# A change to a kernel

A Trainium2 kernel in Tile for eight cores. Each change is traced through the code before it is run; then its result is given, and at the end why.

## The inputs

From the reference program:

~~~python
kernel_name = 'mk_cond_resid_d2_seqx_r2_f672d7'
_drawn_inputs = setup_float32
def setup_float32(seed: int=0):
    np.random.seed(seed)
    _w = jnp.asarray
    def _rec_inputs():
        import jax
        import jax.numpy as jnp
        _rk = jax.random.key(0)
        x = -0.000125 + 0.9999 * jax.random.normal(jax.random.fold_in(_rk, 1), (16, 512, 512), jnp.float32)
        _lenS = 512 - jax.random.randint(jax.random.fold_in(_rk, 7), (16,), 0, max(1, 512 // 4) + 1, jnp.int32)
        _lenS2 = 512 - jax.random.randint(jax.random.fold_in(_rk, 8), (16,), 0, max(1, 512 // 4) + 1, jnp.int32)
        cond_1024 = -0.00493535 + 1.00056 * jax.random.normal(jax.random.fold_in(_rk, 11), (16, 512), jnp.float32)
        return (x, cond_1024)
    x, cond_1024 = _rec_inputs()
    def _L0_cond_setup():
        import jax, jax.numpy as jnp
        import numpy as np
        import math
        N, T, D, H = (64, 256, 512, 512)
        key = jax.random.key(0)
        k1, k2, k3, k4 = jax.random.split(key, 4)
        x = jax.random.normal(k1, (N, T, D), dtype=jnp.float32)
        h0 = jax.random.normal(k2, (N, H), dtype=jnp.float32)
        Wx = jax.random.normal(k3, (D, 4 * H), dtype=jnp.float32) / math.sqrt(D)
        Wh = jax.random.normal(k4, (H, 4 * H), dtype=jnp.float32) / math.sqrt(H)
        b = jnp.zeros((4 * H,), dtype=jnp.float32)
        return {'x': x, 'h0': h0, 'Wx': Wx, 'Wh': Wh, 'b': b}
    _L0_cond_all = _L0_cond_setup()
    _L0_cond_in = {k: v for k, v in _L0_cond_all.items() if k in ('Wx', 'Wh', 'b')}
    del _L0_cond_all
    def _L1_cond_setup():
        import jax, jax.numpy as jnp
        import numpy as np
        N, T, D, H = (128, 256, 512, 512)
        key = jax.random.key(0)
        k1, k2, k3, k4 = jax.random.split(key, 4)
        x = jax.random.normal(k1, (N, T, D), dtype=jnp.float32)
        h0 = jax.random.normal(k2, (N, H), dtype=jnp.float32)
        Wx = jax.random.normal(k3, (D, H), dtype=jnp.float32) / np.sqrt(D)
        Wh = jax.random.normal(k4, (H, H), dtype=jnp.float32) / np.sqrt(H)
        b = jnp.zeros((H,), dtype=jnp.float32)
        return {'x': x, 'h0': h0, 'Wx': Wx, 'Wh': Wh, 'b': b}
    _L1_cond_all = _L1_cond_setup()
    _L1_cond_in = {k: v for k, v in _L1_cond_all.items() if k in ('Wx', 'Wh', 'b')}
    del _L1_cond_all
    return {'x': x, 'cond_1024': cond_1024, 'L0_cond_Wx': _L0_cond_in['Wx'], 'L0_cond_Wh': _L0_cond_in['Wh'], 'L0_cond_b': _L0_cond_in['b'], 'L1_cond_Wx': _L1_cond_in['Wx'], 'L1_cond_Wh': _L1_cond_in['Wh'], 'L1_cond_b': _L1_cond_in['b']}
def setup_float32(seed=0):
    import zlib
    import numpy as np
    out = dict(_drawn_inputs(seed))
    spreads = {'L0_cond_b': (0.0, 0.1), 'L1_cond_b': (0.0, 0.1)}
    factors = {}
    for name, (base, spread) in spreads.items():
        noise = np.random.default_rng([zlib.crc32(name.encode()), seed]).standard_normal(out[name].shape)
        drawn = base * np.exp(spread * noise) if base else spread * noise
        out[name] = jnp.asarray(drawn.astype(out[name].dtype))
    for name, factor in factors.items():
        out[name] = (out[name] * factor).astype(out[name].dtype)
    return out
def setup_inputs():
    return {k: jnp.asarray(v).astype(jnp.bfloat16) for k, v in setup_float32(0).items()}
~~~

## The kernel

This version passes the check below.

~~~python
import concourse.bass as bass
import concourse.tile as tile
from concourse import mybir
from concourse.kernels.custom_comms.operand import get_peer_info
from concourse.libnrt import ArmIdentity
from concourse.masks import make_identity
AF = mybir.ActivationFunctionType
ALU = mybir.AluOpType
BF = mybir.dt.bfloat16
F32 = mybir.dt.float32
NB = 4
T = 512
XB = 32
NXB = T // XB
GROUPS = [32] * 14 + [16] * 3 + [8, 4, 4]
START = [sum(GROUPS[:i]) for i in range(len(GROUPS))]
NG = len(GROUPS)
PIECES = [(n,) for n in GROUPS[:-1]] + [(2, 1, 1)]
TAIL = sum(n <= 8 for n in GROUPS)
XCHUNKS = [(1, 4), (4, 8), (8, 12), (12, 16)]
ORDER = [
    ("B", 0, 3, 0), ("g", 3, 1, 0), ("g", 3, 2, 0), ("f", 3, 3, 0), ("g", 3, 3, 0), ("B", 0, 2, 0), ("f", 3, 2, 0),
    ("B", 0, 1, 0), ("f", 3, 1, 0), ("g", 2, 3, 0), ("g", 2, 2, 0), ("f", 2, 2, 0), ("g", 2, 1, 0), ("f", 1, 1, 0),
    ("B", 0, 0, 0), ("f", 1, 2, 0), ("f", 3, 0, 0), ("f", 2, 3, 0), ("f", 2, 1, 0), ("A", 0, 0, 0), ("f", 1, 3, 0),
    ("f", 0, 3, 0), ("g", 0, 2, 0), ("f", 0, 2, 0), ("g", 0, 3, 0), ("g", 1, 3, 0), ("g", 0, 1, 0), ("g", 1, 2, 0),
    ("f", 1, 0, 0), ("f", 0, 1, 0), ("f", 0, 0, 0), ("g", 1, 1, 0), ("f", 2, 0, 0), ("o", 0, 3, 0), ("o", 2, 3, 0),
    ("o", 1, 3, 0), ("o", 3, 3, 0), ("g", 3, 0, 0), ("o", 1, 2, 0), ("g", 2, 0, 0), ("g", 0, 0, 0), ("g", 1, 0, 0),
    ("o", 3, 2, 0), ("o", 0, 2, 0), ("o", 2, 2, 0), ("o", 3, 1, 0), ("o", 1, 1, 0), ("o", 0, 0, 0), ("o", 2, 1, 0),
    ("A", 0, 3, 1), ("o", 0, 1, 0), ("A", 0, 2, 1), ("o", 1, 0, 0), ("o", 3, 0, 0), ("A", 0, 1, 1), ("o", 2, 0, 0),
]
ACT_ORDER = [
    ("T", 1, -1), ("Ao", 1, -1), ("Ao", 0, -1), ("T", 0, -1), ("Af", 3, 0), ("Af", 2, 0), ("Ag", 3, 0),
    ("Ag", 2, 0), ("Af", 1, 0), ("Ag", 1, 0), ("Af", 0, 0), ("Ao", 3, 0), ("T", 3, 0), ("T", 2, 0),
    ("Ag", 0, 0), ("Ao", 2, 0),
]
DVE_ORDER = [
    ("S", 0, -1), ("H", 2, -1), ("H", 1, -1), ("H", 0, -1), ("M", 3, 0), ("M", 2, 0), ("S", 3, 0),
    ("S", 2, 0), ("M", 1, 0), ("M", 0, 0), ("S", 1, 0), ("H", 3, 0),
]
SLOT = {"g": 0, "i": 1, "f": 2, "o": 3}
RG = 4
COL = {"i": 0, "f": 512, "o": 1024, "g": 1536}
ARMS = 128
def input_shard_spec():
    return {
        "x": (("core_b", "hbm"), None, None),
        "cond_1024": (("core_b", "hbm"), None),
    }
class Streams:
    def __init__(self, tc, tag, engines):
        self.engines = engines
        self.sem = {e: tc.alloc_semaphore(f"{tag}_{e}") for e in engines}
        self.sems = list(self.sem.values())
        self.total = {}
        self.by = {}
        self.pos = {}
        self.ops = {e: [] for e in engines}
    def add(self, e, key, waits, fn, signal=True, sem=None, n=None):
        op = {"waits": waits, "fn": fn, "sem": None, "know": None}
        if signal:
            s = sem or self.sem[e]
            self.total[s] = self.total.get(s, 0) + 1
            self.by.setdefault(s, []).append(op)
            self.pos[key] = (s, n or self.total[s])
            op["sem"] = s
            op["n"] = n or self.total[s]
        self.ops[e].append(op)
    def reduce(self):
        at = {e: 0 for e in self.engines}
        know = {e: {} for e in self.engines}
        fired = {}
        makers = {}
        for s, ops in self.by.items():
            for op in ops:
                makers.setdefault((s, op["n"]), []).append(op)
        moved = True
        while moved:
            moved = False
            for e in self.engines:
                while at[e] < len(self.ops[e]):
                    op = self.ops[e][at[e]]
                    need = {}
                    for key in op["waits"]:
                        s, n = key[1:] if key[0] == "ext" else self.pos.get(key, (None, 0))
                        if n > 0:
                            need[s] = max(n, need.get(s, 0))
                    if any(s in self.total and fired.get(s, 0) < n for s, n in need.items()):
                        break
                    k = know[e]
                    new = {s: n for s, n in need.items() if n > k.get(s, 0)}
                    told = {}
                    for s, n in new.items():
                        for m in makers.get((s, n), []):
                            for s2, n2 in m["know"].items():
                                if s2 != s:
                                    told[s2] = max(n2, told.get(s2, 0))
                    op["need"] = [(s, n) for s, n in new.items() if told.get(s, 0) < n]
                    for s, n in list(new.items()) + list(told.items()):
                        k[s] = max(n, k.get(s, 0))
                    op["know"] = dict(k)
                    if op["sem"] is not None:
                        fired[op["sem"]] = fired.get(op["sem"], 0) + 1
                    at[e] += 1
                    moved = True
        assert all(at[e] == len(self.ops[e]) for e in self.engines), "the static orders deadlock"
    def emit(self, e):
        eng = self.engines[e]
        rank = {self.sem[o]: i for i, o in enumerate(("act", "pe", "dve"))}
        rank[self.sem[e]] = -1
        for op in self.ops[e]:
            items = sorted(op["need"], key=lambda it: rank.get(it[0], -2))
            for sem, n in items[:-1]:
                eng.wait_ge(sem, n)
            ins = op["fn"]()
            if items:
                ins.wait_op(items[-1][0], items[-1][1], "sem-ge")
            if op["sem"] is not None:
                ins.then_inc(op["sem"], 1)
def kernel(tc, ins, outs):
    nc = tc.nc
    pe, act, dve, pool, sp = nc.tensor, nc.scalar, nc.vector, nc.gpsimd, nc.sync
    out = outs[0]
    pid = nc.partition_id()
    with tc.sbuf_pool(name="sb", bufs=1) as sb, tc.psum_pool(name="ps", bufs=1) as ps, \
            tc.tile_pool(name="dram", bufs=1, space=bass.MemoryType.DRAM) as dr:
        Wh0 = sb.tile([128, 4, 2048], BF, name="Wh0")
        Wx0 = sb.tile([128, 4, 2048], BF, name="Wx0")
        Wh1 = sb.tile([128, 4, 512], BF, name="Wh1")
        Wx1 = sb.tile([128, 4, 512], BF, name="Wx1")
        ident = sb.tile([128, 128], BF, name="ident")
        ones = sb.tile([128, 128], BF, name="ones")
        b1m = sb.tile([128, 512], BF, name="b1m")
        b0r = sb.tile([16, 128], BF, name="b0r")
        b0f = sb.tile([128, 16], F32, name="b0f")
        c0r = sb.tile([NB, 512], BF, name="c0r")
        c0T = sb.tile([128, 4, NB], BF, name="c0T")
        xs0 = sb.tile([128, 512], BF, name="xs0")
        xs = sb.tile([128, NXB, 512], BF, name="xs")
        xT0 = sb.tile([128, 4, NB, XB], BF, name="xT0")
        xT = sb.tile([128, NXB, 4, NB, XB], BF, name="xT")
        xW = sb.tile([128, T, 4, 16], BF, name="xW")
        Ht = sb.tile([128, T * 16], BF, name="Ht")
        x1 = [sb.tile([128, 32, 16], BF, name=f"x1_{i}") for i in range(2)]
        h1 = [sb.tile([128, 32, 16], BF, name=f"h1_{i}") for i in range(2)]
        y = [sb.tile([128, 4, NB, 32], BF, name=f"y_{i}") for i in range(2)]
        x1t = [sb.tile([128, 16, n], BF, name=f"x1t{i}") for i, n in enumerate(GROUPS[-TAIL:])]
        h1t = [sb.tile([128, 16, n], BF, name=f"h1t{i}") for i, n in enumerate(GROUPS[-TAIL:])]
        yt = [sb.tile([(4 if g < NG - TAIL else 16) * n, 512], BF, name=f"yt{g}") for g, n in enumerate(GROUPS)]
        gath = [dr.tile([3, 4 * n, 512], BF, name=f"gath{g}") for g, n in enumerate(GROUPS[:NG - TAIL])]
        GI = [[sb.tile([128, 24], F32, name=f"GI{j}{p}") for p in range(2)] for j in range(4)]
        FO = [[sb.tile([128, 2 * NB], F32, name=f"FO{j}{p}") for p in range(2)] for j in range(4)]
        Ct = [[sb.tile([128, 12], F32, name=f"C{j}{p}") for p in range(2)] for j in range(4)]
        Tt = [[sb.tile([128, NB], F32, name=f"T{j}{p}") for p in range(2)] for j in range(4)]
        zero = sb.tile([128, 512], BF, name="zero")
        B = [ps.tile([128, 512], F32, name=f"B{i}") for i in range(8)]
        for b in range(NB):
            act.dma_start(out=xs0[b * XB:(b + 1) * XB, :], in_=ins["x"][b, 0:XB, :])
        Wx_v = ins["L0_cond_Wx"][:, :].rearrange("(k p) c -> p k c", p=128)
        Wh_v = ins["L0_cond_Wh"][:, :].rearrange("(k p) c -> p k c", p=128)
        for q in range(4):
            sp.dma_start(out=Wx0[:, q, :], in_=Wx_v[:, q, :])
        act.dma_start(out=b0r[:], in_=ins["L0_cond_b"][:].rearrange("(m p) -> m p", p=128))
        act.dma_start(out=c0r[:], in_=ins["cond_1024"][:, :])
        for q in range(4):
            sp.dma_start(out=Wh0[:, q, :], in_=Wh_v[:, q, :])
        make_identity(nc, ident[:])
        for j in range(4):
            for p in range(2):
                dve.memset(Ct[j][p][:], 0.0)
                dve.memset(GI[j][p][:], 0.0)
                dve.memset(GI[j][p][:].rearrange("p (d b three) -> p d b three", d=2, three=3)[:, 0, :, 1], 1.0)
                dve.memset(GI[j][p][:].rearrange("p (d b three) -> p d b three", d=2, three=3)[:, 1, :, 0], 1.0)
        pool.memset(ones[:], 1.0)
        pool.memset(b1m[:], 0.0)
        pool.memset(zero[:], 0.0)
        for g in range(NG):
            pool.memset(yt[g][0:4 * GROUPS[g], :], 0.0)
        pe.matmul(B[6][:, 0:16], b0r[:], ident[0:16, 0:16], start=True, stop=True)
        dve.tensor_copy(b0f[:], B[6][:, 0:16])
        dve.tensor_scalar_mul(b0f[:, 0:4], b0f[:, 0:4], 0.5)
        for k in range(4):
            pe.matmul(B[5][:, k * NB:(k + 1) * NB], c0r[:, k * 128:(k + 1) * 128], ident[0:NB, 0:NB], start=True, stop=True)
        dve.tensor_copy(c0T[:], B[5][:, 0:16].rearrange("p (k b) -> p k b", k=4))
        for k in range(4):
            pe.matmul(B[4][:, k * 128:(k + 1) * 128], xs0[:, k * 128:(k + 1) * 128], ident[:], start=True, stop=True)
        dve.tensor_copy(xT0[:].rearrange("p k b t -> p (k b t)"), B[4][:])
        def project(src, j, n):
            g = "ifog"[n // 4]
            k = n % 4
            c = COL[g] + j * 128
            return pe.matmul(B[j][:, n // 4 * 128:(n // 4 + 1) * 128], Wx0[:, k, c:c + 128],
                             src[:, k, :, :].rearrange("p b t -> p (b t)"), start=(k == 0), stop=(k == 3))
        def evacuate(eng, blk, j, gi):
            g = "ifog"[gi]
            dst = xW[:, blk * XB:(blk + 1) * XB, j, SLOT[g] * NB:(SLOT[g] + 1) * NB].rearrange("p t b -> p b t")
            src = B[j][:, gi * 128:(gi + 1) * 128].rearrange("p (b t) -> p b t", b=NB)
            bias = b0f[:, gi * 4 + j:gi * 4 + j + 1]
            half = 0.5 if g == "i" else 1.0
            if eng is act:
                return act.activation(dst, src, AF.Identity, bias=bias, scale=half)
            return dve.tensor_scalar(dst, src, half, bias, ALU.mult, ALU.add)
        for j in range(4):
            for n in range(16):
                project(xT0, j, n)
            for gi in range(4):
                evacuate(act if j % 2 == 0 else dve, 0, j, gi)
        for k in range(4):
            dve.tensor_scalar_mul(Wh0[:, k, 0:512], Wh0[:, k, 0:512], 0.5)
        l0 = Streams(tc, "l0", {"pe": pe, "act": act, "dve": dve})
        both = [tc.alloc_semaphore(f"both{j}") for j in range(4)]
        l1 = Streams(tc, "l1", {"pe": pe, "act": act, "dve": dve})
        fin = tc.alloc_semaphore("fin")
        outsem = tc.alloc_semaphore("outsem")
        sent = tc.alloc_semaphore("sent")
        zsem = tc.alloc_semaphore("zsem")
        xsem = [tc.alloc_semaphore(f"xsem{i}") for i in range(len(XCHUNKS))]
        wsem = tc.alloc_semaphore("wsem")
        xwsem = [None] + [tc.alloc_semaphore(f"xwsem{i}") for i in range(1, NXB)]
        hsem = [[tc.alloc_semaphore(f"hsem{g}_{i}") for i in range(len(PIECES[g]))] for g in range(NG)]
        gsem = [tc.alloc_semaphore(f"gsem{g}") for g in range(NG)]
        at = {}
        for k in range(ARMS):
            arm = ArmIdentity(k, n=ARMS)
            at[arm.logical] = arm.pa
        PAIR, GATHER = 8, 16
        def hid(t, k):
            if t < 0:
                return c0T[:, k, :]
            return Ht[:, t * 16 + k * NB:t * 16 + (k + 1) * NB]
        def group(m, t):
            lo = t - (t - m * RG // 8) % RG
            return max(lo, 0), min(lo + RG, T)
        left = {}
        def l0_pe(ty, k, j, t):
            m = j if ty in "gA" else 4 + j
            lo, hi = group(m, t)
            bank = B[m]
            if ty in "AB":
                if t == lo:
                    free = ("Ag", j, t - 1) if ty == "A" else ("Ao", j, t - 1)
                    s0 = 0 if ty == "A" else 2 * NB
                    arrived = [("ext", xwsem[blk], PAIR) for blk in range(lo // XB, (hi - 1) // XB + 1) if blk > 0]
                    l0.add("pe", ("A", m, t), [free] + arrived, lambda: pe.matmul(
                        bank[:, 0:(hi - lo) * 2 * NB], ident[:], xW[:, lo:hi, j, s0:s0 + 2 * NB], start=True, stop=False, skip_group_check=True), signal=False)
                return
            free = {"g": ("Ag", j, t - 1), "f": ("Ao", j, t - 1), "o": ("Af", j, t)}[ty]
            left[(ty, j, t)] = left.get((ty, j, t), 0) + 1
            last = left[(ty, j, t)] == 4
            gates = {"g": "gi", "f": "f", "o": "o"}[ty]
            for n, g in enumerate(gates):
                c = COL[g] + j * 128
                d = ((t - lo) * 2 + SLOT[g] % 2) * NB
                fin_mm = last and n == len(gates) - 1
                end = fin_mm and t == hi - 1 and ty != "f"
                l0.add("pe", ("P" + ty, j, t), [("H", k, t - 1), free], lambda d=d, c=c, end=end: pe.matmul(
                    bank[:, d:d + NB], Wh0[:, k, c:c + 128], hid(t - 1, k), start=False, stop=end, skip_group_check=True), signal=fin_mm)
        def l0_ew(kind, j, t):
            p, q = t % 2, (t + 1) % 2
            gi = GI[j][p][:]
            by3 = gi.rearrange("p (d b three) -> p d b three", d=2, three=3)
            C3 = Ct[j][p][:].rearrange("p (b three) -> p b three", three=3)[:, :, 2]
            Cp = Ct[j][q][:].rearrange("p (b three) -> p b three", three=3)[:, :, 2]
            F, O, TT = FO[j][p][:, 0:NB], FO[j][p][:, NB:2 * NB], Tt[j][p]
            dg = (t - group(j, t)[0]) * 2 * NB
            df = (t - group(4 + j, t)[0]) * 2 * NB
            if kind == "Ag":
                dst = bass.AP(gi.tensor, gi.offset + 2, [gi.ap[0], [11, 2], [3, NB]])
                l0.add("act", (kind, j, t), [("Pg", j, t)], lambda: act.activation(
                    dst, B[j][:, dg:dg + 2 * NB].rearrange("p (d b) -> p d b", d=2), AF.Tanh), sem=both[j], n=2 * t + 2)
            elif kind == "Af":
                l0.add("act", (kind, j, t), [("Pf", j, t)], lambda: act.activation(F, B[4 + j][:, df:df + NB], AF.Sigmoid))
            elif kind == "Ao":
                l0.add("act", (kind, j, t), [("Po", j, t)], lambda: act.activation(O, B[4 + j][:, df + NB:df + 2 * NB], AF.Sigmoid))
            elif kind == "T":
                l0.add("act", (kind, j, t), [("S", j, t)], lambda: act.activation(TT[:], C3, AF.Tanh, scale=0.5))
            elif kind == "M":
                l0.add("dve", (kind, j, t), [("Af", j, t)], lambda: dve.tensor_tensor(by3[:, 1, :, 2], F, Cp, ALU.mult), sem=both[j], n=2 * t + 2)
            elif kind == "S":
                l0.add("dve", (kind, j, t), [("M", j, t), ("Ag", j, t)], lambda: dve.tensor_tensor_scan(
                    Ct[j][p][:], gi[:, 0:12], gi[:, 12:24], 0.0, ALU.mult, ALU.add))
            elif kind == "H":
                l0.add("dve", (kind, j, t), [("T", j, t), ("Ao", j, t)], lambda: dve.tensor_tensor(hid(t, j), O, TT[:], ALU.mult))
        for n in range(-2, T + 2):
            for ty, k, j, off in ORDER:
                if 0 <= n + off < T:
                    l0_pe(ty, k, j, n + off)
            for kind, j, off in ACT_ORDER + DVE_ORDER:
                if 0 <= n + off < T:
                    l0_ew(kind, j, n + off)
        for blk in range(NXB):
            ch = next((i for i, (lo, hi) in enumerate(XCHUNKS) if lo <= blk < hi), None)
            if ch is None:
                l1.add("act", ("tc", 0), [], lambda: act.copy(
                    xT[:, 0].rearrange("p k b t -> p (k b t)"), xT0[:].rearrange("p k b t -> p (k b t)")))
                continue
            bank = B[4 + blk % 2]
            for k in range(4):
                l1.add("pe", ("tp", blk), [("ext", xsem[ch], 64), ("tc", blk - 2)], lambda bank=bank, k=k, blk=blk: pe.matmul(
                    bank[:, k * 128:(k + 1) * 128], xs[:, blk, k * 128:(k + 1) * 128], ident[:], start=True, stop=True), signal=(k == 3))
            l1.add("dve", ("tc", blk), [("tp", blk)], lambda bank=bank, blk=blk: dve.tensor_copy(
                xT[:, blk].rearrange("p k b t -> p (k b t)"), bank[:]))
            for j in range(4):
                for n in range(16):
                    l1.add("pe", ("pp", blk, j), [("tc", blk), ("ev", blk - 1, j)], lambda blk=blk, j=j, n=n: project(xT[:, blk], j, n),
                           signal=(n == 15))
                e = "act" if j % 2 == 0 else "dve"
                for gi in range(4):
                    l1.add(e, ("ev", blk, j), [("pp", blk, j)], lambda e=e, blk=blk, j=j, gi=gi: evacuate(act if e == "act" else dve, blk, j, gi),
                           signal=(gi == 3))
        R = [B[0], B[1]]
        Y = [B[2], B[3]]
        free_banks = [("ext", wsem, 48), ("ev", NXB - 1, 2), ("ev", NXB - 1, 3)]
        def bias(bank, G, waits):
            for j in range(4):
                l1.add("pe", None, waits, lambda j=j: pe.matmul(
                    bank[:, 0:G * 16].rearrange("p (t c) -> p t c", c=16)[:, :, j * NB:(j + 1) * NB], b1m[:, j * 128:(j + 1) * 128],
                    ones[:, 0:G * NB].rearrange("p (t b) -> p t b", b=NB), start=(j == 0), stop=False, skip_group_check=True), signal=False)
        def inputs(bank, lo, n, src, waits, key):
            for j in range(4):
                for k in range(4):
                    l1.add("pe", key, waits, lambda j=j, k=k: pe.matmul(
                        bank[:, lo * 16:(lo + n) * 16].rearrange("p (t c) -> p t c", c=16)[:, :, j * NB:(j + 1) * NB],
                        Wx1[:, k, j * 128:(j + 1) * 128], src(k), start=False, stop=False, skip_group_check=True),
                        signal=(j == 3 and k == 3))
        def add_x(key, dst, t0, G, waits):
            blk, tb = divmod(t0, XB)
            l1.add("dve", key, waits, lambda: dve.tensor_tensor(
                dst.rearrange("p t (k b) -> p t k b", k=4),
                Ht[:, t0 * 16:(t0 + G) * 16].rearrange("p (t k b) -> p t k b", k=4, b=NB),
                xT[:, blk, :, :, tb:tb + G].rearrange("p k b t -> p t k b"), ALU.add))
        def step(t, bank, c, dst, waits):
            for j in range(4):
                for k in range(4):
                    l1.add("pe", ("r", t), [("h", t - 1)], lambda j=j, k=k: pe.matmul(
                        bank[:, c * 16 + j * NB:c * 16 + (j + 1) * NB], Wh1[:, k, j * 128:(j + 1) * 128],
                        state[t - 1][:, k * NB:(k + 1) * NB], start=False, stop=(j == 3 and k == 3), skip_group_check=True),
                        signal=(j == 3 and k == 3))
            l1.add("act", ("h", t), [("r", t)] + waits, lambda: act.activation(dst, bank[:, c * 16:(c + 1) * 16], AF.Tanh))
            state[t] = dst
        def finish_long(g):
            G, yg, Yb = GROUPS[g], y[g % 2], Y[g % 2]
            xg, hc = x1[g % 2][:, 0:G, :], h1[g % 2][:, 0:G, :]
            l1.add("dve", ("y", g), [("h", START[g] + G - 1), ("tr", g - 2)], lambda: dve.tensor_tensor(
                yg[:].rearrange("p k b t -> p k (b t)")[:, :, 0:NB * G].rearrange("p k (b t) -> p t k b", b=NB),
                xg.rearrange("p t (k b) -> p t k b", k=4),
                hc.rearrange("p t (k b) -> p t k b", k=4), ALU.add))
            for k in range(4):
                l1.add("pe", ("tr", g), [("y", g), ("cp", g - 2)], lambda k=k: pe.matmul(
                    Yb[0:NB * G, k * 128:(k + 1) * 128], yg[:, k].rearrange("p b t -> p (b t)")[:, 0:NB * G], ident[:],
                    start=True, stop=True, skip_group_check=True), signal=(k == 3))
            l1.add("dve", ("cp", g), [("tr", g)], lambda: dve.tensor_copy(yt[g][:], Yb[0:NB * G, :]))
        def finish_short(g):
            G = GROUPS[g]
            for buf, keys, done_ in ((x1t[g - NG], [("x1", g), ("cp", g - 2)], False), (h1t[g - NG], [("h", START[g] + G - 1)], True)):
                for k in range(4):
                    bk = (Y[g % 2], B[4 + g % 2])[k // 2]
                    l1.add("pe", (("tr_lo", g), ("tr", g))[k // 2], keys, lambda k=k, bk=bk, buf=buf, done_=done_: pe.matmul(
                        bk[0:NB * G, k % 2 * 128:(k % 2 + 1) * 128], buf[:, k * NB:(k + 1) * NB, :].rearrange("p b t -> p (b t)"), ident[:],
                        start=(not done_ and k % 2 == 0), stop=done_, skip_group_check=True), signal=(done_ and k % 2 == 1))
            l1.add("dve", ("cp_lo", g), [("tr_lo", g)], lambda: dve.tensor_copy(yt[g][0:NB * G, 0:256], Y[g % 2][0:NB * G, 0:256]))
            e = "act" if g == NG - 1 else "dve"
            l1.add(e, ("cp", g), [("tr", g)], lambda: (act.copy if g == NG - 1 else dve.tensor_copy)(
                yt[g][0:NB * G, 256:512], B[4 + g % 2][0:NB * G, 0:256]))
        state = {-1: c0T[:].rearrange("p k b -> p (k b)")}
        T1 = START[NG - TAIL]
        unfinished, piece = None, 0
        for g, (t0, G) in enumerate(zip(START, GROUPS)):
            if g == NG - TAIL - 1:
                for bank in B[6], B[7]:
                    bias(bank, T - T1, free_banks)
                    blk, tb = divmod(T1, XB)
                    inputs(bank, 0, T - T1, lambda k, blk=blk, tb=tb: xT[:, blk, k, :, tb:tb + T - T1].rearrange("p b t -> p t b"), [], None)
            if g < NG - TAIL:
                bank, xg, hc = R[g % 2], x1[g % 2], h1[g % 2]
                add_x(("x1", g), xg[:, 0:G, :], t0, G, [("ext", hsem[g][0], PAIR), ("pr", g - 2), ("y", g - 2), ("tc", 0)])
                bias(bank, G, [("h", START[g - 1] - 1 if g > 0 else -1)] + free_banks)
                inputs(bank, 0, G, lambda k, xg=xg, G=G: xg[:, 0:G, k * NB:(k + 1) * NB], [("x1", g)], ("pr", g))
                for tl in range(G):
                    step(t0 + tl, bank, tl, hc[:, tl, :], [("y", g - 2)])
                if g < NG - TAIL - 1:
                    finish_long(g)
                else:
                    unfinished = lambda g=g: finish_long(g)
                continue
            t = t0
            for n, sem in zip(PIECES[g], hsem[g]):
                bank = B[6 + piece % 2]
                piece += 1
                arrived = ("ext", sem, PAIR)
                add_x(("x1", g), x1t[g - NG].rearrange("p c t -> p t c")[:, t - t0:t - t0 + n, :], t, n, [arrived])
                inputs(bank, t - T1, n, lambda k, t=t, n=n: Ht[:, t * 16:(t + n) * 16].rearrange("p (t c) -> p t c", c=16)[:, :, k * NB:(k + 1) * NB],
                       [arrived], None)
                for i in range(n):
                    step(t, bank, t - T1, h1t[g - NG].rearrange("p c t -> p t c")[:, t - t0, :], [])
                    if unfinished:
                        unfinished()
                    unfinished = None
                    t += 1
            unfinished = lambda g=g: finish_short(g)
        unfinished()
        rest = [zero, Wh0, Wx0, Wh1, Wx1, ident, ones, b1m, b0f, c0T, xs, xT0, xT, xW, Ht] + x1 + h1 + x1t + h1t + y + B
        for j in range(4):
            for p in range(2):
                rest += [GI[j][p], FO[j][p], Ct[j][p], Tt[j][p]]
        done = {(fin, 5): rest}
        for g in range(NG):
            done[(outsem, g + 1)] = [yt[g]] + gath[g:g + 1]
        l0.reduce()
        l1.reduce()
        with tc.tile_critical(done=done):
            for name, eng in (("pe", pe), ("act", act), ("dve", dve)):
                with eng.If(pid >= 4):
                    l0.emit(name)
                with eng.If(pid < 4):
                    l1.emit(name)
                eng.drain().then_inc(fin, 1)
            for i, (lo, hi) in enumerate(XCHUNKS):
                for b in range(NB):
                    sp.dma_start(out=xs[b * XB:(b + 1) * XB, lo:hi, :],
                                 in_=ins["x"][b, lo * XB:hi * XB, :].rearrange("(n t) d -> t n d", t=XB)).then_inc(xsem[i], 16)
                if i == 0:
                    sp.dma_start(out=Wx1[:], in_=ins["L1_cond_Wx"][:, :].rearrange("(k p) c -> p k c", p=128)).then_inc(wsem, 16)
                    sp.dma_start(out=Wh1[:], in_=ins["L1_cond_Wh"][:, :].rearrange("(k p) c -> p k c", p=128)).then_inc(wsem, 16)
                    sp.dma_start(out=b1m[0:1, :], in_=ins["L1_cond_b"][:].unsqueeze(0)).then_inc(wsem, 16)
            for s, n in [(q, 64) for q in xsem] + [(wsem, 48)]:
                sp.wait_ge(s, n)
            sp.drain().then_inc(fin, 1)
            for arm in pool.switch_core_id(n=ARMS):
                rank = arm.logical % 8
                chip = arm.logical - rank
                def send(dst, src, sem, to, engines):
                    peer = get_peer_info(arm.pa, at[chip + to])
                    mask = peer.peer_dma_mask
                    assert mask.bit_count() == engines, (arm, to, hex(mask))
                    pool.remote_dma(dst, src, remote_sem=sem, local_sem=sent, pid=peer.peer_pid,
                                    routing_id=peer.peer_routing_id, dma_engine_mask=mask)
                    return engines
                def clear():
                    for g in range(NG - TAIL, NG):
                        n = 4 * GROUPS[g]
                        pool.dma_start(out=yt[g][n:4 * n, :], in_=zero[0:3 * n, :]).then_inc(zsem, 16)
                    for g in range(NG - TAIL):
                        pool.dma_start(out=gath[g][:].rearrange("r p d -> p r d"),
                                       in_=zero[0:4 * GROUPS[g], :].unsqueeze(1).to_broadcast([4 * GROUPS[g], 3, 512])).then_inc(zsem, 16)
                    pool.wait_ge(zsem, 16 * NG)
                    pool.drain()
                total = 0
                if rank >= 4:
                    clear()
                    pool.sem_inc(outsem, NG)
                    for g, t0 in enumerate(START):
                        for n, sem in zip(PIECES[g], hsem[g]):
                            pool.wait_ge(l0.sem["dve"], max(l0.pos[("H", k, t0 + n - 1)][1] for k in range(4)))
                            sl = Ht[:, t0 * 16:(t0 + n) * 16]
                            total += send(sl, sl, sem, rank - 4, PAIR)
                            t0 += n
                else:
                    for blk in range(1, NXB):
                        pool.wait_ge(l1.sem["act"], l1.pos[("ev", blk, 2)][1])
                        pool.wait_ge(l1.sem["dve"], l1.pos[("ev", blk, 3)][1])
                        sl = xW[:, blk * XB:(blk + 1) * XB].rearrange("p t j c -> p (t j c)")
                        total += send(sl, sl, xwsem[blk], rank + 4, PAIR)
                    if rank > 0:
                        clear()
                    for g in range(NG):
                        for key in ("cp_lo", g), ("cp", g):
                            if key in l1.pos:
                                pool.wait_ge(*l1.pos[key])
                        if rank == 0:
                            pool.wait_ge(gsem[g], 3 * GATHER)
                        else:
                            n = 4 * GROUPS[g]
                            dst = gath[g][rank - 1] if g < NG - TAIL else yt[g][rank * n:(rank + 1) * n, :]
                            total += send(dst, yt[g][0:n, :], gsem[g], 0, GATHER)
                        pool.sem_inc(outsem, 1)
                if total:
                    pool.wait_ge(sent, total)
            pool.drain().then_inc(fin, 1)
        for g, (t0, G) in enumerate(zip(START, GROUPS)):
            if g < NG - TAIL:
                for b in range(NB):
                    sp.dma_start(out=out[b, t0:t0 + G, :], in_=yt[g][b * G:(b + 1) * G, :])
                sp.dma_start(out=out[4:16, t0:t0 + G, :], in_=gath[g][:].rearrange("r (b t) d -> (r b) t d", b=NB))
            else:
                sp.dma_start(out=out[:, t0:t0 + G, :], in_=yt[g][:])
~~~

## The check

Each version is built for the chip and then run in the instruction-level simulator with its race detector on. The run must end, and the outputs must be finite and agree with the reference within bounds. A version can fail by a data race, a semaphore race, a deadlock, NaN or inf, wrong values, a read of memory that it has not written, or a refusal by the build. The simulator fills memory that was never written with NaN and refuses most reads of bytes that still belong to an earlier tile. Tile gives a tile its slot at its first write; tiles of one tag take their slots in the order in which the code first writes them, while other ready work may be reordered; a deadlock over slots is found when the kernel is built.

## Change 1, to the kernel above

~~~diff
--- before.py
+++ after.py
@@ -17,25 +17,27 @@
 NG = len(GROUPS)
 PIECES = [(n,) for n in GROUPS[:-1]] + [(2, 1, 1)]
 TAIL = sum(n <= 8 for n in GROUPS)
+PB = [(0, 8), (8, 32)] + [(i * XB, (i + 1) * XB) for i in range(1, NXB)]
+NPB = len(PB)
 XCHUNKS = [(1, 4), (4, 8), (8, 12), (12, 16)]
 ORDER = [
-    ("B", 0, 3, 0), ("g", 3, 1, 0), ("g", 3, 2, 0), ("f", 3, 3, 0), ("g", 3, 3, 0), ("B", 0, 2, 0), ("f", 3, 2, 0),
-    ("B", 0, 1, 0), ("f", 3, 1, 0), ("g", 2, 3, 0), ("g", 2, 2, 0), ("f", 2, 2, 0), ("g", 2, 1, 0), ("f", 1, 1, 0),
-    ("B", 0, 0, 0), ("f", 1, 2, 0), ("f", 3, 0, 0), ("f", 2, 3, 0), ("f", 2, 1, 0), ("A", 0, 0, 0), ("f", 1, 3, 0),
-    ("f", 0, 3, 0), ("g", 0, 2, 0), ("f", 0, 2, 0), ("g", 0, 3, 0), ("g", 1, 3, 0), ("g", 0, 1, 0), ("g", 1, 2, 0),
-    ("f", 1, 0, 0), ("f", 0, 1, 0), ("f", 0, 0, 0), ("g", 1, 1, 0), ("f", 2, 0, 0), ("o", 0, 3, 0), ("o", 2, 3, 0),
-    ("o", 1, 3, 0), ("o", 3, 3, 0), ("g", 3, 0, 0), ("o", 1, 2, 0), ("g", 2, 0, 0), ("g", 0, 0, 0), ("g", 1, 0, 0),
-    ("o", 3, 2, 0), ("o", 0, 2, 0), ("o", 2, 2, 0), ("o", 3, 1, 0), ("o", 1, 1, 0), ("o", 0, 0, 0), ("o", 2, 1, 0),
-    ("A", 0, 3, 1), ("o", 0, 1, 0), ("A", 0, 2, 1), ("o", 1, 0, 0), ("o", 3, 0, 0), ("A", 0, 1, 1), ("o", 2, 0, 0),
+    ("A", 0, 0, 0), ("g", 1, 1, 0), ("B", 0, 3, 0), ("g", 1, 2, 0), ("g", 1, 3, 0), ("f", 1, 3, 0), ("B", 0, 2, 0),
+    ("f", 1, 1, 0), ("f", 1, 2, 0), ("f", 3, 3, 0), ("g", 3, 1, 0), ("B", 0, 0, 0), ("f", 3, 2, 0), ("g", 3, 2, 0),
+    ("f", 2, 0, 0), ("f", 3, 1, 0), ("g", 3, 3, 0), ("g", 2, 3, 0), ("f", 2, 1, 0), ("f", 0, 1, 0), ("f", 0, 3, 0),
+    ("f", 2, 3, 0), ("g", 0, 1, 0), ("g", 2, 1, 0), ("g", 0, 3, 0), ("g", 2, 2, 0), ("f", 0, 2, 0), ("f", 2, 2, 0),
+    ("g", 0, 2, 0), ("f", 1, 0, 0), ("f", 3, 0, 0), ("f", 0, 0, 0), ("o", 1, 1, 0), ("o", 2, 1, 0), ("o", 3, 1, 0),
+    ("o", 0, 1, 0), ("g", 1, 0, 0), ("g", 3, 0, 0), ("g", 0, 0, 0), ("g", 2, 0, 0), ("o", 1, 3, 0), ("o", 3, 3, 0),
+    ("o", 2, 3, 0), ("o", 0, 3, 0), ("o", 2, 2, 0), ("o", 0, 2, 0), ("o", 3, 0, 0), ("o", 3, 2, 0), ("o", 1, 2, 0),
+    ("A", 0, 2, 1), ("o", 2, 0, 0), ("o", 0, 0, 0), ("o", 1, 0, 0), ("A", 0, 3, 1), ("A", 0, 1, 1), ("B", 0, 1, 1),
 ]
 ACT_ORDER = [
-    ("T", 1, -1), ("Ao", 1, -1), ("Ao", 0, -1), ("T", 0, -1), ("Af", 3, 0), ("Af", 2, 0), ("Ag", 3, 0),
-    ("Ag", 2, 0), ("Af", 1, 0), ("Ag", 1, 0), ("Af", 0, 0), ("Ao", 3, 0), ("T", 3, 0), ("T", 2, 0),
-    ("Ag", 0, 0), ("Ao", 2, 0),
+    ("Ao", 0, -1), ("T", 0, -1), ("Af", 1, 0), ("Af", 3, 0), ("Ag", 1, 0), ("Ag", 3, 0), ("Af", 2, 0),
+    ("Ag", 2, 0), ("Af", 0, 0), ("Ao", 1, 0), ("T", 1, 0), ("T", 3, 0), ("Ag", 0, 0), ("Ao", 3, 0),
+    ("T", 2, 0),
 ]
 DVE_ORDER = [
-    ("S", 0, -1), ("H", 2, -1), ("H", 1, -1), ("H", 0, -1), ("M", 3, 0), ("M", 2, 0), ("S", 3, 0),
-    ("S", 2, 0), ("M", 1, 0), ("M", 0, 0), ("S", 1, 0), ("H", 3, 0),
+    ("H", 3, -1), ("H", 2, -1), ("H", 0, -1), ("M", 1, 0), ("M", 3, 0), ("S", 1, 0), ("S", 3, 0),
+    ("M", 2, 0), ("M", 0, 0), ("S", 2, 0), ("H", 1, 0),
 ]
 SLOT = {"g": 0, "i": 1, "f": 2, "o": 3}
 RG = 4
@@ -131,12 +133,10 @@
         ones = sb.tile([128, 128], BF, name="ones")
         b1m = sb.tile([128, 512], BF, name="b1m")
         b0r = sb.tile([16, 128], BF, name="b0r")
-        b0f = sb.tile([128, 16], F32, name="b0f")
         c0r = sb.tile([NB, 512], BF, name="c0r")
         c0T = sb.tile([128, 4, NB], BF, name="c0T")
         xs0 = sb.tile([128, 512], BF, name="xs0")
         xs = sb.tile([128, NXB, 512], BF, name="xs")
-        xT0 = sb.tile([128, 4, NB, XB], BF, name="xT0")
         xT = sb.tile([128, NXB, 4, NB, XB], BF, name="xT")
         xW = sb.tile([128, T, 4, 16], BF, name="xW")
         Ht = sb.tile([128, T * 16], BF, name="Ht")
@@ -153,16 +153,9 @@
         Tt = [[sb.tile([128, NB], F32, name=f"T{j}{p}") for p in range(2)] for j in range(4)]
         zero = sb.tile([128, 512], BF, name="zero")
         B = [ps.tile([128, 512], F32, name=f"B{i}") for i in range(8)]
-        for b in range(NB):
-            act.dma_start(out=xs0[b * XB:(b + 1) * XB, :], in_=ins["x"][b, 0:XB, :])
-        Wx_v = ins["L0_cond_Wx"][:, :].rearrange("(k p) c -> p k c", p=128)
-        Wh_v = ins["L0_cond_Wh"][:, :].rearrange("(k p) c -> p k c", p=128)
-        for q in range(4):
-            sp.dma_start(out=Wx0[:, q, :], in_=Wx_v[:, q, :])
+        act.dma_start(out=xs0[:], in_=ins["x"][:, 0:XB, :])
         act.dma_start(out=b0r[:], in_=ins["L0_cond_b"][:].rearrange("(m p) -> m p", p=128))
         act.dma_start(out=c0r[:], in_=ins["cond_1024"][:, :])
-        for q in range(4):
-            sp.dma_start(out=Wh0[:, q, :], in_=Wh_v[:, q, :])
         make_identity(nc, ident[:])
         for j in range(4):
             for p in range(2):
@@ -173,39 +166,13 @@
         pool.memset(ones[:], 1.0)
         pool.memset(b1m[:], 0.0)
         pool.memset(zero[:], 0.0)
-        for g in range(NG):
-            pool.memset(yt[g][0:4 * GROUPS[g], :], 0.0)
-        pe.matmul(B[6][:, 0:16], b0r[:], ident[0:16, 0:16], start=True, stop=True)
-        dve.tensor_copy(b0f[:], B[6][:, 0:16])
-        dve.tensor_scalar_mul(b0f[:, 0:4], b0f[:, 0:4], 0.5)
+        for k in range(4):
+            pe.matmul(B[4][:, k * 128:(k + 1) * 128], xs0[:, k * 128:(k + 1) * 128], ident[:], start=True, stop=True)
+        dve.tensor_copy(xT[:, 0].rearrange("p k b t -> p (k b t)"), B[4][:])
+        dve.tensor_scalar_mul(b0r[0:4, :], b0r[0:4, :], 0.5)
         for k in range(4):
             pe.matmul(B[5][:, k * NB:(k + 1) * NB], c0r[:, k * 128:(k + 1) * 128], ident[0:NB, 0:NB], start=True, stop=True)
         dve.tensor_copy(c0T[:], B[5][:, 0:16].rearrange("p (k b) -> p k b", k=4))
-        for k in range(4):
-            pe.matmul(B[4][:, k * 128:(k + 1) * 128], xs0[:, k * 128:(k + 1) * 128], ident[:], start=True, stop=True)
-        dve.tensor_copy(xT0[:].rearrange("p k b t -> p (k b t)"), B[4][:])
-        def project(src, j, n):
-            g = "ifog"[n // 4]
-            k = n % 4
-            c = COL[g] + j * 128
-            return pe.matmul(B[j][:, n // 4 * 128:(n // 4 + 1) * 128], Wx0[:, k, c:c + 128],
-                             src[:, k, :, :].rearrange("p b t -> p (b t)"), start=(k == 0), stop=(k == 3))
-        def evacuate(eng, blk, j, gi):
-            g = "ifog"[gi]
-            dst = xW[:, blk * XB:(blk + 1) * XB, j, SLOT[g] * NB:(SLOT[g] + 1) * NB].rearrange("p t b -> p b t")
-            src = B[j][:, gi * 128:(gi + 1) * 128].rearrange("p (b t) -> p b t", b=NB)
-            bias = b0f[:, gi * 4 + j:gi * 4 + j + 1]
-            half = 0.5 if g == "i" else 1.0
-            if eng is act:
-                return act.activation(dst, src, AF.Identity, bias=bias, scale=half)
-            return dve.tensor_scalar(dst, src, half, bias, ALU.mult, ALU.add)
-        for j in range(4):
-            for n in range(16):
-                project(xT0, j, n)
-            for gi in range(4):
-                evacuate(act if j % 2 == 0 else dve, 0, j, gi)
-        for k in range(4):
-            dve.tensor_scalar_mul(Wh0[:, k, 0:512], Wh0[:, k, 0:512], 0.5)
         l0 = Streams(tc, "l0", {"pe": pe, "act": act, "dve": dve})
         both = [tc.alloc_semaphore(f"both{j}") for j in range(4)]
         l1 = Streams(tc, "l1", {"pe": pe, "act": act, "dve": dve})
@@ -215,7 +182,9 @@
         zsem = tc.alloc_semaphore("zsem")
         xsem = [tc.alloc_semaphore(f"xsem{i}") for i in range(len(XCHUNKS))]
         wsem = tc.alloc_semaphore("wsem")
-        xwsem = [None] + [tc.alloc_semaphore(f"xwsem{i}") for i in range(1, NXB)]
+        wxsem = [tc.alloc_semaphore(f"wxsem{i}") for i in range(4)]
+        whsem = {g: tc.alloc_semaphore(f"whsem_{g}") for g in "ifog"}
+        xwsem = [tc.alloc_semaphore(f"xwsem{i}") for i in range(NPB)]
         hsem = [[tc.alloc_semaphore(f"hsem{g}_{i}") for i in range(len(PIECES[g]))] for g in range(NG)]
         gsem = [tc.alloc_semaphore(f"gsem{g}") for g in range(NG)]
         at = {}
@@ -239,7 +208,7 @@
                 if t == lo:
                     free = ("Ag", j, t - 1) if ty == "A" else ("Ao", j, t - 1)
                     s0 = 0 if ty == "A" else 2 * NB
-                    arrived = [("ext", xwsem[blk], PAIR) for blk in range(lo // XB, (hi - 1) // XB + 1) if blk > 0]
+                    arrived = [("ext", xwsem[blk], PAIR) for blk, (b0, b1) in enumerate(PB) if b0 < hi and b1 > lo]
                     l0.add("pe", ("A", m, t), [free] + arrived, lambda: pe.matmul(
                         bank[:, 0:(hi - lo) * 2 * NB], ident[:], xW[:, lo:hi, j, s0:s0 + 2 * NB], start=True, stop=False, skip_group_check=True), signal=False)
                 return
@@ -252,7 +221,8 @@
                 d = ((t - lo) * 2 + SLOT[g] % 2) * NB
                 fin_mm = last and n == len(gates) - 1
                 end = fin_mm and t == hi - 1 and ty != "f"
-                l0.add("pe", ("P" + ty, j, t), [("H", k, t - 1), free], lambda d=d, c=c, end=end: pe.matmul(
+                loaded = ("scale", k) if g == "i" else ("ext", whsem[g], 16)
+                l0.add("pe", ("P" + ty, j, t), [("H", k, t - 1), free, loaded], lambda d=d, c=c, end=end: pe.matmul(
                     bank[:, d:d + NB], Wh0[:, k, c:c + 128], hid(t - 1, k), start=False, stop=end, skip_group_check=True), signal=fin_mm)
         def l0_ew(kind, j, t):
             p, q = t % 2, (t + 1) % 2
@@ -280,6 +250,9 @@
                     Ct[j][p][:], gi[:, 0:12], gi[:, 12:24], 0.0, ALU.mult, ALU.add))
             elif kind == "H":
                 l0.add("dve", (kind, j, t), [("T", j, t), ("Ao", j, t)], lambda: dve.tensor_tensor(hid(t, j), O, TT[:], ALU.mult))
+        for k in range(4):
+            l0.add("dve", ("scale", k), [("ext", whsem["i"], 16)], lambda k=k: dve.tensor_scalar_mul(
+                Wh0[:, k, 0:512], Wh0[:, k, 0:512], 0.5))
         for n in range(-2, T + 2):
             for ty, k, j, off in ORDER:
                 if 0 <= n + off < T:
@@ -287,29 +260,58 @@
             for kind, j, off in ACT_ORDER + DVE_ORDER:
                 if 0 <= n + off < T:
                     l0_ew(kind, j, n + off)
-        for blk in range(NXB):
-            ch = next((i for i, (lo, hi) in enumerate(XCHUNKS) if lo <= blk < hi), None)
-            if ch is None:
-                l1.add("act", ("tc", 0), [], lambda: act.copy(
-                    xT[:, 0].rearrange("p k b t -> p (k b t)"), xT0[:].rearrange("p k b t -> p (k b t)")))
-                continue
-            bank = B[4 + blk % 2]
-            for k in range(4):
-                l1.add("pe", ("tp", blk), [("ext", xsem[ch], 64), ("tc", blk - 2)], lambda bank=bank, k=k, blk=blk: pe.matmul(
-                    bank[:, k * 128:(k + 1) * 128], xs[:, blk, k * 128:(k + 1) * 128], ident[:], start=True, stop=True), signal=(k == 3))
-            l1.add("dve", ("tc", blk), [("tp", blk)], lambda bank=bank, blk=blk: dve.tensor_copy(
-                xT[:, blk].rearrange("p k b t -> p (k b t)"), bank[:]))
+        for k in range(4):
+            l1.add("dve", ("scale", k), [("ext", wxsem[k], 16)], lambda k=k: dve.tensor_scalar_mul(
+                Wx0[:, k, 0:512], Wx0[:, k, 0:512], 0.5))
+        def project(blk, j, k, gates):
+            lo, hi = PB[blk]
+            n = NB * (hi - lo)
+            for g in gates:
+                loaded = ("scale", k) if g == "i" else ("ext", wxsem[k], 16)
+                c, d = COL[g] + j * 128, SLOT[g] * n
+                last_mm = k == 3 and g == gates[-1]
+                l1.add("pe", ("pp", blk, j), [loaded, ("tc", lo // XB)], lambda c=c, d=d, last_mm=last_mm: pe.matmul(
+                    B[j][:, d:d + n], Wx0[:, k, c:c + 128], xT[:, lo // XB, k, :, lo % XB:lo % XB + hi - lo],
+                    start=False, stop=last_mm, skip_group_check=True), signal=last_mm)
+        def begin(blk, j):
+            n = NB * (PB[blk][1] - PB[blk][0])
+            sel = ident[0:16, 0:16].rearrange("p (g j) -> p j g", g=4)[:, j]
+            for d, gates, m in ((0, 1, 3), (n, 1, 0), (2 * n, 2, 1)):
+                l1.add("pe", None, [("ev", blk - 1, j)], lambda d=d, gates=gates, m=m: pe.matmul(
+                    B[j][:, d:d + gates * n], b0r[:], sel[:, m:m + gates].unsqueeze(2).to_broadcast([16, gates, n]),
+                    start=(d == 0), stop=False, skip_group_check=True), signal=False)
+        def evacuate(blk, j):
+            lo, hi = PB[blk]
+            dst = xW[:, lo:hi, j, :].rearrange("p t c -> p c t")
+            src = B[j][:, 0:16 * (hi - lo)].rearrange("p (c t) -> p c t", c=16)
+            e, fn = ("act", act.copy) if j % 2 == 0 else ("dve", dve.tensor_copy)
+            l1.add(e, ("ev", blk, j), [("pp", blk, j)], lambda: fn(dst, src))
+        for blk, (lo, hi) in enumerate(PB):
+            xb = lo // XB
+            if xb > 0:
+                ch = next(i for i, (c0, c1) in enumerate(XCHUNKS) if c0 <= xb < c1)
+                bank = B[4 + xb % 2]
+                for k in range(4):
+                    l1.add("pe", ("tp", xb), [("ext", xsem[ch], 64), ("tc", xb - 2)], lambda bank=bank, k=k, xb=xb: pe.matmul(
+                        bank[:, k * 128:(k + 1) * 128], xs[:, xb, k * 128:(k + 1) * 128], ident[:], start=True, stop=True), signal=(k == 3))
+                l1.add("dve", ("tc", xb), [("tp", xb)], lambda bank=bank, xb=xb: dve.tensor_copy(
+                    xT[:, xb].rearrange("p k b t -> p (k b t)"), bank[:]))
+            if blk == 0:
+                for j in range(4):
+                    begin(blk, j)
+                for k in range(4):
+                    for j in range(4):
+                        project(blk, j, k, "gfoi")
+            else:
+                for j in range(4):
+                    begin(blk, j)
+                    for k in range(4):
+                        project(blk, j, k, "gfoi")
             for j in range(4):
-                for n in range(16):
-                    l1.add("pe", ("pp", blk, j), [("tc", blk), ("ev", blk - 1, j)], lambda blk=blk, j=j, n=n: project(xT[:, blk], j, n),
-                           signal=(n == 15))
-                e = "act" if j % 2 == 0 else "dve"
-                for gi in range(4):
-                    l1.add(e, ("ev", blk, j), [("pp", blk, j)], lambda e=e, blk=blk, j=j, gi=gi: evacuate(act if e == "act" else dve, blk, j, gi),
-                           signal=(gi == 3))
+                evacuate(blk, j)
         R = [B[0], B[1]]
         Y = [B[2], B[3]]
-        free_banks = [("ext", wsem, 48), ("ev", NXB - 1, 2), ("ev", NXB - 1, 3)]
+        free_banks = [("ext", wsem, 48), ("ev", NPB - 1, 2), ("ev", NPB - 1, 3)]
         def bias(bank, G, waits):
             for j in range(4):
                 l1.add("pe", None, waits, lambda j=j: pe.matmul(
@@ -372,7 +374,7 @@
                     inputs(bank, 0, T - T1, lambda k, blk=blk, tb=tb: xT[:, blk, k, :, tb:tb + T - T1].rearrange("p b t -> p t b"), [], None)
             if g < NG - TAIL:
                 bank, xg, hc = R[g % 2], x1[g % 2], h1[g % 2]
-                add_x(("x1", g), xg[:, 0:G, :], t0, G, [("ext", hsem[g][0], PAIR), ("pr", g - 2), ("y", g - 2), ("tc", 0)])
+                add_x(("x1", g), xg[:, 0:G, :], t0, G, [("ext", hsem[g][0], PAIR), ("pr", g - 2), ("y", g - 2)])
                 bias(bank, G, [("h", START[g - 1] - 1 if g > 0 else -1)] + free_banks)
                 inputs(bank, 0, G, lambda k, xg=xg, G=G: xg[:, 0:G, k * NB:(k + 1) * NB], [("x1", g)], ("pr", g))
                 for tl in range(G):
@@ -398,7 +400,7 @@
                     t += 1
             unfinished = lambda g=g: finish_short(g)
         unfinished()
-        rest = [zero, Wh0, Wx0, Wh1, Wx1, ident, ones, b1m, b0f, c0T, xs, xT0, xT, xW, Ht] + x1 + h1 + x1t + h1t + y + B
+        rest = [zero, Wh0, Wx0, Wh1, Wx1, ident, ones, b1m, b0r, c0T, xs, xT, xW, Ht] + x1 + h1 + x1t + h1t + y + B
         for j in range(4):
             for p in range(2):
                 rest += [GI[j][p], FO[j][p], Ct[j][p], Tt[j][p]]
@@ -414,16 +416,28 @@
                 with eng.If(pid < 4):
                     l1.emit(name)
                 eng.drain().then_inc(fin, 1)
-            for i, (lo, hi) in enumerate(XCHUNKS):
-                for b in range(NB):
-                    sp.dma_start(out=xs[b * XB:(b + 1) * XB, lo:hi, :],
-                                 in_=ins["x"][b, lo * XB:hi * XB, :].rearrange("(n t) d -> t n d", t=XB)).then_inc(xsem[i], 16)
-                if i == 0:
-                    sp.dma_start(out=Wx1[:], in_=ins["L1_cond_Wx"][:, :].rearrange("(k p) c -> p k c", p=128)).then_inc(wsem, 16)
-                    sp.dma_start(out=Wh1[:], in_=ins["L1_cond_Wh"][:, :].rearrange("(k p) c -> p k c", p=128)).then_inc(wsem, 16)
-                    sp.dma_start(out=b1m[0:1, :], in_=ins["L1_cond_b"][:].unsqueeze(0)).then_inc(wsem, 16)
-            for s, n in [(q, 64) for q in xsem] + [(wsem, 48)]:
-                sp.wait_ge(s, n)
+            Wx_v = ins["L0_cond_Wx"][:, :].rearrange("(k p) c -> p k c", p=128)
+            Wh_v = ins["L0_cond_Wh"][:, :].rearrange("(k p) c -> p k c", p=128)
+            sp.dma_start(out=Wx0[:, 0, :], in_=Wx_v[:, 0, :]).then_inc(wxsem[0], 16)
+            with sp.If(pid >= 4):
+                for g in "igfo":
+                    sl = slice(COL[g], COL[g] + 512)
+                    sp.dma_start(out=Wh0[:, :, sl], in_=Wh_v[:, :, sl]).then_inc(whsem[g], 16)
+                for sem in [wxsem[0]] + list(whsem.values()):
+                    sp.wait_ge(sem, 16)
+            with sp.If(pid < 4):
+                for q in range(1, 4):
+                    sp.dma_start(out=Wx0[:, q, :], in_=Wx_v[:, q, :]).then_inc(wxsem[q], 16)
+                for i, (lo, hi) in enumerate(XCHUNKS):
+                    for b in range(NB):
+                        sp.dma_start(out=xs[b * XB:(b + 1) * XB, lo:hi, :],
+                                     in_=ins["x"][b, lo * XB:hi * XB, :].rearrange("(n t) d -> t n d", t=XB)).then_inc(xsem[i], 16)
+                    if i == 0:
+                        sp.dma_start(out=Wx1[:], in_=ins["L1_cond_Wx"][:, :].rearrange("(k p) c -> p k c", p=128)).then_inc(wsem, 16)
+                        sp.dma_start(out=Wh1[:], in_=ins["L1_cond_Wh"][:, :].rearrange("(k p) c -> p k c", p=128)).then_inc(wsem, 16)
+                        sp.dma_start(out=b1m[0:1, :], in_=ins["L1_cond_b"][:].unsqueeze(0)).then_inc(wsem, 16)
+                for sem, n in [(q, 16) for q in wxsem] + [(q, 64) for q in xsem] + [(wsem, 48)]:
+                    sp.wait_ge(sem, n)
             sp.drain().then_inc(fin, 1)
             for arm in pool.switch_core_id(n=ARMS):
                 rank = arm.logical % 8
@@ -436,6 +450,9 @@
                                     routing_id=peer.peer_routing_id, dma_engine_mask=mask)
                     return engines
                 def clear():
+                    if rank >= 4:
+                        for g in range(NG):
+                            pool.memset(yt[g][0:4 * GROUPS[g], :], 0.0)
                     for g in range(NG - TAIL, NG):
                         n = 4 * GROUPS[g]
                         pool.dma_start(out=yt[g][n:4 * n, :], in_=zero[0:3 * n, :]).then_inc(zsem, 16)
@@ -455,10 +472,10 @@
                             total += send(sl, sl, sem, rank - 4, PAIR)
                             t0 += n
                 else:
-                    for blk in range(1, NXB):
+                    for blk, (lo, hi) in enumerate(PB):
                         pool.wait_ge(l1.sem["act"], l1.pos[("ev", blk, 2)][1])
                         pool.wait_ge(l1.sem["dve"], l1.pos[("ev", blk, 3)][1])
-                        sl = xW[:, blk * XB:(blk + 1) * XB].rearrange("p t j c -> p (t j c)")
+                        sl = xW[:, lo:hi].rearrange("p t j c -> p (t j c)")
                         total += send(sl, sl, xwsem[blk], rank + 4, PAIR)
                     if rank > 0:
                         clear()
~~~

### Trace

1. The diff, in order:
   - `PB`, `NPB`: 17 projection blocks, (0,8), (8,32), (32,64) … (480,512).
   - `ORDER`, `ACT_ORDER`, `DVE_ORDER`: rewritten static orders of the l0 stream.
   - `b0f` and `xT0` go; `xs0` is loaded by one DMA; the preamble fills `xT[:, 0]`, halves rows 0:4 of `b0r`, and fills `c0T`.
   - The preamble projection, `yt` memsets and weight DMAs go.
   - New semaphores `wxsem`, `whsem`; `xwsem` has 17 entries.
   - l0 waits for `whsem`, and gains `scale` operations; l1 gains `scale`, `begin`, a new `project` and `evacuate` on banks B[0..3].
   - `sp.If` branches load weights by role; `clear()` gains memsets; the send loop runs over `PB`.

2. `xs0` load: the source is [4,32,512] and the destination is [128,512]. Row b*32+t matches the flat order. The kept line `out=out[:, t0:t0 + G, :], in_=yt[g][:]` has the same kind of 3-D against 2-D pairing, so element counts suffice. `c0r` as [NB,512] from the equally sharded `cond_1024` fixes the shard at 4 rows.

3. Does `begin` put the right bias in the right columns? `b0r` row g*4+j holds gate g of "ifog". `sel` for j has columns g = i, f, o, g. Triple (0,1,3) puts g at slot 0; (n,1,0) puts i at slot 1; (2n,2,1) puts f and o at slots 2 and 3. For PB[0], n = 32 and the bank uses 128 columns; for PB[1], n = 96 and 384 columns; later n = 128 and 512 columns, exactly one 2 KiB bank.

4. Accumulation bits: only the `d == 0` matmul has `start=True`. The Trainium skill's PSUM page says such a matmul clears the bits of the whole bank without clearing data, and later matmuls overwrite where the bit is clear. The other two bias matmuls therefore overwrite, set bits, and `project` adds. Every column is covered before `project` adds to it.

5. Evacuation: `src` as "p (c t)" with c = slot*4+b agrees with d = SLOT*n and the (b,t) order of the moving operand. `dst` is `xW[:, lo:hi, j, :]`. The next block's `begin` waits for `("ev", blk-1, j)`. The i-gate halving is now in `Wx0[:, k, 0:512]` and `b0r[0:4]`, both before use: PE waits for `("scale", k)`, the bias is halved in the preamble. Consistent.

6. Weights in l0: `loaded = ("scale", k) if g == "i" else ("ext", whsem[g], 16)`. Each gate has its own DMA and semaphore, awaited at the full 16. `scale` waits for `whsem["i"]`. In l1, `wxsem[k]` is likewise one DMA each; rank ≥ 4 also receives `Wx0[:, 0]` and waits for it. No shared count.

7. xW arrival: group [5,9) for m = 2 overlaps PB[0] and PB[1], and `b0 < hi and b1 > lo` selects both. The sender waits for `("ev", blk, 2)` and `("ev", blk, 3)`; on each engine these follow j = 0 and j = 1, so all four columns sets are ready. Seventeen sends match seventeen semaphores.

8. yt on ranks 0 to 3: `finish_long` writes all of `yt[g]`; `finish_short` writes columns 0:256 and 256:512. Rank ≥ 4 memsets rows 0:4G in `clear()`, before its drain. Closed.

9. `ORDER`, counted per column j. g: j=1 has k 1,3,0,2; j=2 has 1,3,2,0; j=3 has 1,3,2,0; j=0 has 1,3,0,2. f and o also come to 16 each. A has 0 now, 2,3,1 ahead; B has 3,2,0 now, 1 ahead. Each opening matmul precedes its gate matmuls: `("B", 0, 0, 0)` before `("f", 2, 0, 0)`, and `("B", 0, 1, 1)` after all o with j=1. No loss here.

10. `ACT_ORDER`, counted. It needs Af, Ag, Ao, T for four j: 16. The new rows hold 7 + 7 + 1 = 15. Af: 1,3,2,0. Ag: 1,3,2,0. T: 0,1,3,2. Ao: 0,1,3. `("Ao", 2, …)` is absent. The old list had `("Ao", 2, 0)` at its end.

11. `DVE_ORDER`, counted. It needs M, S, H for four j: 12. The new rows hold 7 + 4 = 11. M: 1,3,2,0. H: 3,2,0,1. S: 1,3,2. `("S", 0, …)` is absent; the old list opened with it.

12. Could something else emit them? The only callers are `for kind, j, off in ACT_ORDER + DVE_ORDER:` and `l0_ew(kind, j, n + off)`. Nothing else writes the `O` half, `FO[j][p][:, NB:2 * NB]`; `Af` writes only columns 0:4. No memset touches `FO`.

13. Does the missing key stop the build or deadlock? `self.pos.get(key, (None, 0))` returns n = 0, and `if n > 0` drops the wait. `H(2,t)` therefore waits only for `("T", 2, t)`, and f of j=2 loses its wait on `Ao`. `reduce()` reaches the end, since no absent operation is needed. PE's f matmuls for t still follow o of t-1, which waited for `Af(2,t-1)`; ACT reads nothing else in bank B[6], so no collision arises.

14. Trip t = 0 on ranks 4 to 7: `Af(2,0)` writes `FO[2][0][:, 0:4]`; `S(2,0)` and `T(2,0)` run; then `H(2,0)` computes `O * TT` with O = `FO[2][0][:, 4:8]`, never written, thus NaN. `Ht` columns 8:12 become NaN, and step t = 1 matmuls with k = 2 spread it to every gate. At t = 1, `FO[2][1]` is the same. Sent `Ht` pieces carry it to l1 and the outputs.

15. The absent `S(0)`: `T(0,t)` reads `Ct[0][p]` still zero from the memset, giving `TT` = 0 and a hidden part of 0 until the NaN spreads. That alone would be finite wrong values. `T(0,t+2)` rewrites `Tt[0][p]`, but `Ao(0,t+2)` ahead of it on ACT depends on all `H(·,t+1)`, so `H(0,t)` has read it; no race.

16. Ranking: the NaN read by `H(2,0)` is certain on every schedule and comes in the first step, ahead of wrong values from `S(0)`. Its cause is an unwritten operand, in a tile with a slot of its own; with the NaN fill the expected symptom is a NaN on the way. The forecast is failure by NaN, with the unwritten-read label as the alternative.

Verdict before the run: it produces NaN or inf (chance of passing: 3 in 100).

### Result

The version read memory that it had not written, or went out of bounds.

~~~text
concourse.bass_interp.WorkerFailure: Worker process crashed during simulation: 5 (exit code 1), 6 (exit code 1), 7 (exit code 1), 8 (exit code 1)
Worker 5 raised RuntimeError: Attempt to read data for sbuf tensor FO20_185 (id: 65) accessed memory that's uninitialized
(The other workers' errors are in this exception's `raised`, and on stderr.)
~~~

## Trying a fix

Steps 10, 12 and 14 found this fault: `FO20` is `FO[2][0]`, whose `O` half only the missing `("Ao", 2, …)` writes, and `H(2,0)` reads it on all four reported workers. Step 11's missing `("S", 0, …)` is the same slip and is mended too.

~~~diff
--- before.py
+++ after.py
@@ -34,9 +34,9 @@
     ("Ao", 0, -1), ("T", 0, -1), ("Af", 1, 0), ("Af", 3, 0), ("Ag", 1, 0), ("Ag", 3, 0), ("Af", 2, 0),
     ("Ag", 2, 0), ("Af", 0, 0), ("Ao", 1, 0), ("T", 1, 0), ("T", 3, 0), ("Ag", 0, 0), ("Ao", 3, 0),
-    ("T", 2, 0),
+    ("T", 2, 0), ("Ao", 2, 0),
 ]
 DVE_ORDER = [
     ("H", 3, -1), ("H", 2, -1), ("H", 0, -1), ("M", 1, 0), ("M", 3, 0), ("S", 1, 0), ("S", 3, 0),
-    ("M", 2, 0), ("M", 0, 0), ("S", 2, 0), ("H", 1, 0),
+    ("M", 2, 0), ("M", 0, 0), ("S", 2, 0), ("H", 1, 0), ("S", 0, 0),
 ]
 SLOT = {"g": 0, "i": 1, "f": 2, "o": 3}
~~~

The lists then hold 16 and 12 entries. `Ao(2,t)` follows `Af(2,t)` and precedes `H(2,t)`; `S(0,t)` follows `M(0,t)` and precedes `T(0,t)`. The restored keys bring back waits, so a cycle is the new risk; walking the three orders finds none: `Ag(0,t)` needs no later DVE work, and `B` of j=2 waits for the previous `Ao`. A fault hidden in the new projection or loading path remains possible. Chance of passing: 88 in 100.

The patched version passed the check.

The pass confirms both restored entries together; neither was run alone, and the patched version was not run on a chip. The patch cures the fault by restoring the missing work and its waits, and gives up nothing of the change. `("S", 0, -1)` at the head of `DVE_ORDER` would do as well. In the try, "on all four reported workers" guesses at left-out lines: only worker 5's error is printed, and it names no reader.

## Why change 1 failed

The deciding rule is the check's refusal of a read of unwritten memory, met by the code's silent dropping of an unknown key: `reduce()` orders only the operations it is given and never asks whether a named one is missing. Before the change the order lists were complete. By the code, a chip would be harmed too (not run): that output gate is never computed, so stale bytes would multiply into `Ht`.

The trace in hindsight. The verdict named NaN or inf, not the reported result, which step 16 gave only as the alternative, though the cause it gave is the real one. Steps 10 and 12 decided it.

Step 14, "`Ht` columns 8:12 become NaN", is false for this run: the simulator refused the read, so no NaN spread. Step 16, "the expected symptom is a NaN on the way", is false for the same reason.

The absent `S(0)` of step 11 is mended in the patched version too; its effect alone is not run. The patched version keeps the bias, load, arrival and `yt` lines, and `ORDER` as well, so its pass leaves the checks of steps 2 to 9 unrefuted in the simulator.

To carry over. When a change rewrites hand-made order lists, count that every kind occurs once for each index, and check whether a lookup of a missing key drops the wait silently, so that a reader meets a tile nothing wrote. Where the check refuses unwritten reads, forecast the refusal rather than the NaN.
